# A change to a kernel

A Trainium2 kernel in raw Bass. Each change is traced through the code before it is run; then its result is given, and at the end why.

## The inputs

From the reference program:

~~~python
kernel_name = 'mk_early_fusion_d1_tok_img1024_r4_02913f'
~~~

The reference program's inputs, by name, type and shape:

~~~text
x: float32 [8, 256, 256, 3]
txt: float32 [8, 128, 256]
L0_tok_ccm: float32 [3, 3]
L0_tok_ccm_bias: float32 [3]
L0_tok_shifts: float32 [3, 16]
L0_tok_slopes: float32 [3, 16]
L0_tok_conv_w: float32 [3, 1]
L0_tok_conv_b: float32 [1]
L0_attn_W_DKV: float32 [256, 64]
L0_attn_W_UK: float32 [64, 256]
L0_attn_W_UV: float32 [64, 256]
L0_attn_W_UQ: float32 [256, 256]
L0_attn_W_O: float32 [256, 256]
L0_ffn_router_w: float32 [256, 8]
L0_ffn_w1: float32 [8, 256, 1024]
L0_ffn_w2: float32 [8, 1024, 256]
L0_ffn_bias: float32 [1, 1, 256]
~~~

## The kernel

This version passes the check below. Parts that the changes do not touch are left out, as marked.

~~~python
from collections import namedtuple
from contextlib import ExitStack
import numpy as np
import concourse.bass as bass
from concourse import mybir
F32 = mybir.dt.float32
F32R = mybir.dt.float32r
BF16 = mybir.dt.bfloat16
I32 = mybir.dt.int32
U32 = mybir.dt.uint32
ALU = mybir.AluOpType
ACT = mybir.ActivationFunctionType
AX_X = mybir.AxisListType.X
P = 128
B = 8
NT = 3
T = NT * P
DIM = 256
KC = DIM // P
LAT = 64
HEADS = 16
HD = DIM // HEADS
HALF = HEADS // 2
CH = 3
PTS = 16
E = 8
TOPK = 2
FFN = 1024
FC = FFN // P
TILES = B * NT
CAP = TILES * P // E
CT = CAP // P
SLOTS = TOPK * E * CAP
EPS = 1e-5
SCALE = 1.0 / np.sqrt(HD)
MASKED = -1.0e30
Q_PARTS = (0, 0, 0, 1, 1, 2)
K_PARTS = (0, 1, 2, 0, 1, 0)
MROW = len(Q_PARTS) * HD
MPARTS = 2
SROWS = MROW + MPARTS
GH = 4
BANK_TILES = ((0, 2), (1,))
NW = KC * FFN
TOKENS = B * T
OUT_ROWS = TOKENS + P
ROW = DIM + 4
ROUTER_STEPS = 29
RANK_STEP = 24
FAR = float(1 << 20)
NPRM = 9 + 3 + 48 + 48 + 3 + 1 + DIM
MAT_UK = KC * P + KC * DIM
MAT_WO = MAT_UK + 2 * DIM
NMAT = MAT_WO + KC * DIM + KC * E
Programs = namedtuple("Programs", "sync gpsimd tensor scalar vector")
def rows_to_all(ap, n):
    return bass.AP(tensor=ap.tensor, offset=ap.offset, ap=[[0, P], [1, n]])
def build(nc, x, txt, params, mats, w1, w2, out):
    slot_rows = nc.dram_tensor("slot_rows", [SLOTS, ROW], F32, kind="Internal").ap()
    with ExitStack() as ctx:
        def sb(name, shape, dt=F32):
            return ctx.enter_context(nc.sbuf_tensor(name, shape, dt))
        def sem(name):
            return ctx.enter_context(nc.semaphore(name))
        banks = [ctx.enter_context(nc.psum_tensor(f"bank{i}", [P, 512], F32)) for i in range(2)]
        s_bank = ctx.enter_context(nc.psum_tensor("s_bank", [P, 3, 512], F32))
        t_bank = ctx.enter_context(nc.psum_tensor("t_bank", [P, 3, 512], F32))
# ... lines 68 to 75 left out
        with ExitStack() as attention:
            def lent(name, shape, dt=F32):
                return attention.enter_context(nc.sbuf_tensor(name, shape, dt))
# ... lines 79 to 82 left out
        def _(sp):
            before.sync(sp)
            behind.sync(sp)
        @block.gpsimd
        def _(pool):
            before.gpsimd(pool)
            behind.gpsimd(pool)
        @block.tensor
        def _(pe):
            before.tensor(pe)
            behind.tensor(pe)
        @block.scalar
        def _(act):
            before.scalar(act)
            behind.scalar(act)
        @block.vector
        def _(dve):
            before.vector(dve)
            behind.vector(dve)
def front(nc, common, lent, wr, w_in, routed, x, txt, params, mats, w1, w2, slot_rows, out):
    ident, banks, s_bank, t_bank, buf, sem = common
    sent, sent_last, res_out = routed
    IT = NT - 1
    W = DIM
    KE = TOPK * E
    NG = 2
    FIRST, LAST = -1, 2 * B + 4
    def live(b):
        return 0 <= b < B
    def turn_live(n):
        return 0 <= n < 2 * B
    def late(b):
        return 2 <= b < B
# ... lines 116 to 141 left out
    rw = mat[:, MAT_WO + KC * DIM:NMAT].rearrange("p (c e) -> p c e", c=KC)
    xin = [wr[q][:, 0:CH * IT * W].rearrange("p (c j w) -> p c j w", j=IT, c=CH) for q in range(2)]
    acc = wr[0][:, IT * W * CH:NW].rearrange("p (j w) -> p j w", j=IT)
    stats = buf("stats", [P, NT, 6])
    mv = buf("mv", [P, NT, 2])
    ve = buf("ve", [P, NT])
    rstd = buf("rstd", [P, NT])
    ckvT = buf("ckvT", [P, T])
    mx = buf("mx", [P, NG, NT, GH])
    ms = buf("ms", [P, NG, NT, MPARTS, GH], BF16)
    mT = buf("mT", [MPARTS * GH, NG, T], BF16)
    rs = buf("rs", [P, NG, NT, GH])
    tri = buf("tri", [P, P], BF16)
    ones = buf("ones", [P, P], BF16)
    iota_i = buf("iota_i", [P, TOPK, E], I32)
    base_i = buf("base_i", [P, TOPK, E], I32)
    iota_e = buf("iota_e", [P, TOPK, E])
    base = buf("base", [P, TOPK, E])
    token = buf("token", [P, TILES + 1], I32)
    empty = buf("empty", [P, 1, ROW])
    stats2 = buf("stats2", [P, NT, 6])
    mv2 = buf("mv2", [P, NT, 2])
    ve2 = buf("ve2", [P, NT])
    rstd2 = buf("rstd2", [P, NT])
    row = [buf(f"row{q}", [P, NT, ROW]) for q in range(2)]
    rowT = buf("rowT", [P, KC, T])
    logits = buf("logits", [P, NT, E])
    top = buf("top", [P, NT, 8])
    top_i = buf("top_i", [P, NT, 8], U32)
    top_f = buf("top_f", [P, NT, TOPK])
    shifted = buf("shifted", [P, NT, E])
    expd = buf("expd", [P, NT, E])
    ssum = buf("ssum", [P, NT])
    rsum = buf("rsum", [P, NT])
    etop = buf("etop", [P, NT, TOPK])
    oh = buf("oh", [P, NT, TOPK, E])
    ohb = buf("ohb", [P, NT, KE], BF16)
    seen = buf("seen", [P, NT + 1, KE], BF16)
    pick = buf("pick", [P, NT, TOPK, E])
    ranked = buf("ranked", [P, NT, TOPK, E])
    rank = buf("rank", [P, NT, TOPK])
    first = buf("first", [P, NT, TOPK])
    full = buf("full", [P, NT, TOPK])
    slot_f = buf("slot_f", [P, NT, TOPK])
    slot_i = [buf(f"slot_i{q}", [P, NT, TOPK], I32) for q in range(2)]
    qs = [[lent(f"qs{q}{h}", [SROWS, HALF, T], BF16) for h in range(2)] for q in range(2)]
    ks = [[lent(f"ks{q}{h}", [SROWS, HALF, T], BF16) for h in range(2)] for q in range(2)]
    pt = lent("pt", [P, 4, 2, 2 * T])
    vb = [lent(f"vb{q}", [P, NT, HEADS, 32]) for q in range(2)]
    g = lent("g", [P, CH, IT, W])
    r = lent("r", [P, CH, IT, W])
    xn = lent("xn", [P, NT, DIM])
    xnT = lent("xnT", [P, KC, T])
    cx = lent("cx", [P, NG, T])
# ... lines 196 to 268 left out
    rank_ps = sem("rank_ps")
    slot_done = sem("slot_done")
    res_done = sem("res_done")
    res_last = sem("res_last")
    C = banks[1]
    OVER = 2 * B
    M = [banks[0], t_bank[:, 2, :]]
    M_b = banks[0][:, :].bitcast(BF16)
    NL = len(Q_PARTS) + len(K_PARTS)
    AT = (0, T + P, T)
    PIECES = 4
    def logit_bank(b):
        return C[:, T:T + NT * E] if b < B - 2 else s_bank[:, 0, 0:NT * E]
    def rank_bank(b):
        return C[:, T:T + NT * KE] if b < B - 2 else s_bank[:, 1, 0:NT * KE]
    def project_bank(b, k):
        if k == 0:
            return M[1]
        return s_bank[:, 2, :] if b == B - 1 else M[0]
    def rows_bank(b, c):
        return M[1] if b == B - 1 and c else M[0]
    EARLY = 2
    EARLY_ORDER = (((0, 0), (1, 0), (2, 0), (0, 1), (1, 1), (3, 0), (0, 2), (1, 2), (2, 1), (3, 1), (2, 2), (3, 2)),
                   tuple((k, i) for half in ((0, 1), (2, 3)) for i in range(3) for k in half))
    EARLY_BANKS = (("s0", "s1", "s2", "t0"), (1, "C", 1, "C"))
    def ahead(n, p, place):
        b = n // 2 + (2 if n % 2 else 1)
        i = 2 * p + place + (-3 if n % 2 else 5)
        return (b, *divmod(i, 3)) if late(b) and 0 <= i < 12 else None
    def bank_of(key):
        if key == "C":
            return C
        return M[key] if key in (0, 1) else (s_bank if key[0] == "s" else t_bank)[:, int(key[1]), :]
    def qk_step(b, k, stage):
        return 12 * b + (EARLY_ORDER[b].index((k, stage)) if b < EARLY else 3 * k + stage) + 1
    def part_made(b, k, stage):
        if b == 0:
            mine = [(kk, i) for kk, i in EARLY_ORDER[0] if kk % 2 == k % 2]
            return (part_dve if k % 2 else part_sb), mine.index((k, stage)) + 1
        return part_sb, qk_step(b, k, stage) - 6
    def part_key(b, k):
        return EARLY_BANKS[b][k] if b < EARLY else 1
    def stack_count(b, half):
        return 16 * (NL * (b + 1) - (len(K_PARTS) if half == 0 else 0))
    def stack(queue, b, k, stage, landed=None):
        half, s = k // 2, k % 2
        dst = (ks if s else qs)[b % 2][half]
        queue.wait_ge(*part_made(b, k, stage))
        if b >= 2 and stage == 0:
            queue.wait_ge(t_ready, 12 * (2 * (b - 2) + half + 1))
        for at, piece in enumerate(K_PARTS if s else Q_PARTS):
            if piece == stage:
                queue.dma_start(dst[at:MROW:len(Q_PARTS)], part[k][stage][:, :]).then_inc(landed or stack_in[half], 16)
    def sync(sp):
        def load_x(b):
            if b >= 2:
                sp.wait_ge(g_step, 6 * (b - 2) + 6)
            sp.dma_start(xin[b % 2].rearrange("p c j w -> p (c j w)"), x[b]).then_inc(x_in[b % 2], 16)
        def empty_rows(i):
            if i == 0:
                sp.wait_ge(empty_made, 3)
                sp.dma_start(out[TOKENS:OUT_ROWS, :], empty[:, 0, 0:DIM]).then_inc(zeroed, 16)
            share = SLOTS // P // PIECES
            flat = slot_rows.rearrange("(a p) d -> p a d", p=P)
            sp.dma_start(flat[:, i * share:(i + 1) * share, :],
                         empty[:, :, :].to_broadcast([P, share, ROW])).then_inc(zeroed, 16)
        def store(b):
            if b < B - 1:
                sp.wait_ge(res_done, NT * (b + 1))
            else:
                sp.wait_ge(res_last, 1)
            sp.dma_start(out[b * T:(b + 1) * T, :].rearrange("(t p) d -> p t d", p=P),
                         hid[:, b, :, :]).then_inc(res_out, 16)
# ... lines 342 to 385 left out
    def gpsimd(pool):
# ... lines 387 to 390 left out
        pool.affine_select(out=ident[:, :], in_=ident[:, :], compare_op=ALU.not_equal, fill=1.0, base=0,
                           pattern=[[-1, P]], channel_multiplier=1).then_inc(consts, 1)
        pool.wait_ge(consts, 4)
        pool.tensor_copy(ident_b[:, :], ident[:, :]).then_inc(consts, 1)
# ... lines 395 to 398 left out
        pool.affine_select(out=minus_b[:, :], in_=minus_b[:, :], compare_op=ALU.not_equal, fill=-1.0, base=0,
                           pattern=[[-1, P]], channel_multiplier=1).then_inc(masks, 1)
        pool.affine_select(out=mask_q[:, :], in_=mask_q[:, :], compare_op=ALU.is_ge, fill=MASKED, base=0,
                           pattern=[[-1, P]], channel_multiplier=1).then_inc(masks, 1)
        pool.wait_ge(prm_in, 16)
        pool.tensor_scalar(minus_s[:, :], shift_t.rearrange("p (c n) -> p c n", c=CH)[:, :, 0], -1.0, None,
                           ALU.mult).then_inc(shifts_made, 1)
        for c in range(CH):
            pool.tensor_scalar(curve_w[:, c * PTS:(c + 1) * PTS], slope_t[:, c * PTS:(c + 1) * PTS],
                               conv_t[:, c:c + 1], None, ALU.mult).then_inc(curve_made, 1)
        pool.memset(empty[:, :, :], 0.0).then_inc(empty_made, 1)
        pool.iota(token[:, :], pattern=[[P, TILES + 1]], base=0, channel_multiplier=1).then_inc(empty_made, 1)
        pool.wait_ge(empty_made, 2)
        pool.tensor_copy(empty[:, 0, DIM:DIM + 1].bitcast(I32), token[:, TILES:TILES + 1]).then_inc(empty_made, 1)
        pool.wait_ge(empty_made, 3)
        for q in range(2):
            pool.memset(vb[q][:, :, :, HD:2 * HD], 1.0).then_inc(ones_made, 1)
        pool.wait_ge(ones_made, 2)
        def rstds(b):
            pool.wait_ge(var_done, NT * b + NT)
            pool.tensor_tensor(ve[:, :], mv[:, :, 1], eps_t[:, :], ALU.add).then_inc(ve_done, 1)
            pool.wait_ge(ve_done, b + 1)
            pool.tensor_tensor(rstd[:, :], ve[:, :], neg_half[:, :], ALU.pow).then_inc(rstd_done, 1)
        def rstds2(b):
            pool.wait_ge(var2_done, NT * b + NT)
            pool.tensor_tensor(ve2[:, :], mv2[:, :, 1], eps_t[:, :], ALU.add).then_inc(ve2_done, 1)
            pool.wait_ge(ve2_done, b + 1)
            pool.tensor_tensor(rstd2[:, :], ve2[:, :], neg_half[:, :], ALU.pow).then_inc(rstd2_done, 1)
        def residual(b, t):
            pool.wait_ge(row_done, (NT + 1) * b + NT + 1)
            pool.tensor_tensor(hid[:, b, t, :], hid[:, b, t, :], bias, ALU.add).then_inc(res_done, 1)
        def send(b, i):
            q, (k, t) = b % 2, divmod(i, NT)
            pool.indirect_dma_start(
                out=slot_rows, out_offset=bass.IndirectOffsetOnAxis(ap=slot_i[q][:, t, k:k + 1], axis=0),
                in_=row[q][:, t, :], in_offset=None, bounds_check=SLOTS - 1,
                oob_is_err=False).then_inc(sent_last if b == B - 1 and k else sent[q], 16)
        def clip(n, p, unit):
            pool.wait_ge(exp_done, 3 * (4 * n + p) + unit + 1)
            if unit == 1:
                blocks = pt[:, p, :, AT[1]:AT[1] + P]
            else:
                blocks = pt[:, p, unit // 2, 0:AT[1]].rearrange("p (i c) -> p i c", c=P)[:, 0:4:3, :]
            pool.affine_select(out=blocks, in_=blocks, compare_op=ALU.is_ge, fill=0.0, base=0,
                               pattern=[[0, 2], [1, P]], channel_multiplier=-1).then_inc(clipped, 1)
        rstds(0)
        pool.memset(tri[:, :], 1.0).then_inc(routes_ready, 1)
        pool.memset(ones[:, :], 1.0).then_inc(routes_ready, 1)
        pool.memset(seen[:, :, :], 0.0).then_inc(routes_ready, 1)
        pool.iota(iota_i[:, :, :], pattern=[[0, TOPK], [1, E]], base=0,
                  channel_multiplier=0).then_inc(routes_ready, 1)
        pool.iota(base_i[:, :, :], pattern=[[E * CAP, TOPK], [CAP, E]], base=0,
                  channel_multiplier=0).then_inc(routes_ready, 1)
        for q in range(2):
            pool.memset(row[q][:, :, DIM + 1 + TOPK:ROW], 0.0).then_inc(routes_ready, 1)
        pool.wait_ge(routes_ready, 7)
        pool.affine_select(out=tri[:, :], in_=tri[:, :], compare_op=ALU.is_gt, fill=0.0, base=0,
                           pattern=[[1, P]], channel_multiplier=-1).then_inc(routes_ready, 1)
        pool.tensor_copy(iota_e[:, :, :], iota_i[:, :, :]).then_inc(routes_ready, 1)
        pool.tensor_copy(base[:, :, :], base_i[:, :, :]).then_inc(routes_ready, 1)
        for i in range(3):
            stack(pool, 0, 1, i, stack_soft)
        rstds(1)
        for n in range(FIRST, LAST):
            b, odd = n // 2, n % 2
            for p in range(4):
                for unit in range(3):
# ... lines 466 to 471 left out
                if odd:
                    if p == 1 and live(b - 2):
                        if b == 2:
                            pool.wait_ge(zeroed, 16 * (PIECES + 1))
                        pool.wait_ge(slot_done, b - 1)
                        send(b - 2, 0)
                    if p == 2 and live(b - 2):
# ... lines 479 to 492 left out
    def tensor(pe):
        last = {}
        def scores(n, p, grp):
# ... lines 496 to 507 left out
            for i in range(2):
                h = 2 * p + i
                for j in BANK_TILES[grp]:
                    dst, w = s_region(s_bank, j, i)
                    pe.matmul(dst, q[0:MROW, h, j * P:(j + 1) * P], k[0:MROW, h, 0:w], start=True, stop=False)
                    mm = pe.matmul(dst[:, j * P:(j + 1) * P], ident_b[:, :], mask_q[:, :], start=False, stop=True)
            mm.then_inc(s_ready, 1)
        def shifted_scores(n, p, unit):
            b, half = n // 2, n % 2
# ... lines 517 to 528 left out
            for h, j, col in (((2 * p, 0, 0), (2 * p, 2, T)), ((2 * p, 1, 0), (2 * p + 1, 1, 2 * P)),
                              ((2 * p + 1, 0, 0), (2 * p + 1, 2, T)))[unit]:
                w = T - j * P
                mm = pe.matmul(bank[:, col:col + w], k[:, h, j * P:(j + 1) * P], q[:, h, j * P:T], start=True, stop=True)
            mm.then_inc(t_ready, 1)
        def maxima(n, grp):
            G = NG * n + grp
            pe.wait_ge(m_part, MPARTS * (G + 1))
            take(0, mT_sb, G + 1)
            for j in range(NT):
                mm = pe.transpose(M_b[0:MPARTS * GH, j * P:(j + 1) * P],
                                  ms[:, grp, j, :, :].rearrange("p a h -> p (a h)"), ident_b[:, :])
            mm.then_inc(mT_ps, 1)
        def release(bank):
            for done, value in last.get(bank, ()):
                pe.wait_ge(done, value)
        def take(bank, reader, count):
            release(bank)
            last[bank] = [(reader, count)]
        def join(bank, reader, count):
            last[bank].append((reader, count))
        def values(n, grp):
            G = NG * n + grp
# ... lines 552 to 556 left out
            for j in range(NT):
                for i in range(GH):
                    src = pt[:, 2 * grp + i // 2, i % 2, :]
                    mm = pe.matmul(C[32 * i:32 * i + 32, j * P:T], vb[b % 2][:, j, half * HALF + grp * GH + i, :],
                                   src[:, AT[j]:AT[j] + T - j * P], start=(j == 0), stop=(j == NT - 1))
            mm.then_inc(pv_done, 1)
        def contexts_back(n, grp, beside):
            G = NG * n + grp
            pe.wait_ge(cx_sb, G + 1)
            if beside:
                join("C", cxn_done, G + 1)
            else:
                take("C", cxn_done, G + 1)
            for j in range(NT):
                mm = pe.transpose(C[:, j * P:(j + 1) * P], cx[:, grp, j * P:(j + 1) * P], ident[:, :])
            mm.then_inc(cxT_ps, 1)
        def contexts_out(n, bank):
            pe.wait_ge(cxn_done, NG * n + NG)
            take(bank, cn_sb, n + 1)
            for j in range(NT):
                mm = pe.transpose(M[bank][:, j * P:(j + 1) * P], cxn[n % 2][:, j, :], ident[:, :])
            mm.then_inc(cnT_ps, 1)
        def project(b, k):
            pe.wait_ge(cn_sb, 2 * b + 2)
            take(1 if k == 0 else "last" if b == B - 1 else 0, hid_add, 2 * b + k + 1)
            dst = project_bank(b, k)
            for at, t in enumerate((0, 1) if k == 0 else (2,)):
                for c in range(KC):
                    mm = pe.matmul(dst[:, at * DIM:(at + 1) * DIM], cn[:, c, t * P:(t + 1) * P], wo[:, c, :],
                                   start=(c == 0), stop=(c == KC - 1))
            mm.then_inc(wo_ps, 1)
        def tokens_back(b, c, bank):
            pe.wait_ge(xn_done, NT * b + NT)
            take(bank, xnT_sb, KC * b + c + 1 if b else KC)
            for t in range(NT):
                mm = pe.transpose(M[bank][:, t * P:(t + 1) * P], xn[:, t, c * P:(c + 1) * P], ident[:, :])
            mm.then_inc(xnT_ps, 1)
        def latents(b, bank):
            pe.wait_ge(xnT_sb, KC * b + KC)
            take(bank, ckv_sb, b + 1)
            for c in range(KC):
                mm = pe.matmul(bank_of(bank)[:, 0:T], dkv[:, c, :], xnT[:, c, :], start=(c == 0), stop=(c == KC - 1))
            mm.then_inc(ckv_ps, 1)
        def query_key(b, k, stage):
            half, s = k // 2, k % 2
# ... lines 602 to 613 left out
            else:
                pe.wait_ge(*part_made(b, k, stage - 1))
                mm = pe.matmul(dst, minus_b[:, :], part[k][stage - 1][:, :], start=False, stop=True,
                               skip_group_check=True)
            mm.then_inc(qk_ps, 1)
        def token_values(b, i, bank):
            take(bank, v_sb, 2 * b + i + 1)
            for at, t in enumerate((0, 1) if i == 0 else (2,)):
                mm = pe.matmul(M[bank][:, at * DIM:(at + 1) * DIM], ckvT[:, t * P:(t + 1) * P], uv[:, :],
                               start=True, stop=True)
            mm.then_inc(v_ps, 1)
        def rows_back(b, c):
            pe.wait_ge(row_done, (NT + 1) * b + NT)
            take(1 if b == B - 1 and c else 0, rowT_sb, KC * b + c + 1)
            for t in range(NT):
                mm = pe.transpose(rows_bank(b, c)[:, t * P:(t + 1) * P], row[b % 2][:, t, c * P:(c + 1) * P], ident[:, :])
            mm.then_inc(rowT_ps, 1)
        def route_key(b):
            return "C" if b < B - 2 else "late"
        def router(b):
            pe.wait_ge(rowT_sb, KC * b + KC)
            take(route_key(b), step, ROUTER_STEPS * b + 1)
            dst = logit_bank(b)
            for t in range(NT):
                for c in range(KC):
                    mm = pe.matmul(dst[:, t * E:(t + 1) * E], rowT[:, c, t * P:(t + 1) * P], rw[:, c, :],
                                   start=(c == 0), stop=(c == KC - 1))
            mm.then_inc(log_ps, 1)
        def ranks(b):
            if b == 0:
                pe.wait_ge(routes_ready, 10)
            pe.wait_ge(oh_done, b + 1)
            take(route_key(b), step, ROUTER_STEPS * b + RANK_STEP)
            for t in range(NT):
                dst = rank_bank(b)[:, t * KE:(t + 1) * KE]
                pe.matmul(dst, tri[:, :], ohb[:, t, :], start=True, stop=False)
                mm = pe.matmul(dst, ones[:, :], seen[:, t, :], start=False, stop=True)
            mm.then_inc(rank_ps, 1)
        def turning(count):
            for _ in range(count):
                pe.matmul(t_bank[:, 1, 0:P], ident_b[:, :], ident_b[:, :], start=True, stop=True)
        pe.wait_ge(consts, 5)
        pe.wait_ge(masks, 4)
        pe.wait_ge(relu_done, CH)
        turning(64)
        for c in range(KC):
            tokens_back(0, c, c)
        pe.wait_ge(mats_in, 16)
        pe.wait_ge(prepared, 1)
        latents(0, "C")
        for k, stage in EARLY_ORDER[0]:
            query_key(0, k, stage)
# ... lines 666 to 765 left out
    def scalar(act):
# ... lines 767 to 774 left out
        def exps(n, p, unit):
            at = 3 * (4 * n + p) + unit
            if unit == 0 and p % 2 == 0 and n:
                act.wait_ge(pv_done, NG * (n - 1) + p // 2 + 1)
            act.wait_ge(t_ready, at + 1)
            bank = t_bank[:, at % 2, :]
            if unit == 1:
                ins = act.activation(pt[:, p, :, AT[1]:2 * T], bank.rearrange("p (i c) -> p i c", i=2), ACT.Exp)
            else:
                ins = act.activation(pt[:, p, unit // 2, 0:AT[1]], bank, ACT.Exp)
            ins.then_inc(exp_done, 1)
        def maxima(n, grp):
            act.wait_ge(mT_ps, NG * n + grp + 1)
            if n:
                act.wait_ge(m_in[grp], 16 * MPARTS * n)
            act.activation(mT[:, grp, :], M_b[0:MPARTS * GH, 0:T], ACT.Copy).then_inc(mT_sb, 1)
        def max_rows(n, grp):
            act.wait_ge(mT_sb, NG * n + grp + 1)
            for a in range(MPARTS):
                act.dma_start(qs[(n // 2) % 2][n % 2][MROW + a:MROW + a + 1, grp * GH:(grp + 1) * GH, :],
                              mT[a * GH:(a + 1) * GH, grp, :]).then_inc(m_in[grp], 16)
        def contexts(n, grp):
            G = NG * n + grp
            act.wait_ge(pv_done, G + 1)
            if G >= 2:
                act.wait_ge(cxT_ps, G - 1)
            act.activation(cx[:, grp, :], C[:, 0:T], ACT.Copy).then_inc(cx_sb, 1)
        def contexts_out(n, bank):
            act.wait_ge(cnT_ps, n + 1)
            if n >= 2:
                act.wait_ge(wo_ps, 2 * (n // 2))
            act.activation(cn[:, n % 2, :], M[bank][:, 0:T], ACT.Copy).then_inc(cn_sb, 1)
        def colours(b, d):
            if d == 0:
                act.wait_ge(prm_in, 16)
                act.wait_ge(x_in[b % 2], 16 * (b // 2 + 1))
                if b:
                    act.wait_ge(tok_done, b)
            act.activation(g[:, d, :, :], xin[b % 2][:, 0, :, :], ACT.Identity, bias=cbias[:, d:d + 1],
                           scale=ccm_t[:, d:d + 1]).then_inc(g_base, 1)
        def relus(b, c):
            if b == 0:
                act.wait_ge(shifts_made, 1)
            act.wait_ge(g_step, 6 * b + 4 + c)
            if b:
                act.wait_ge(tok_done, b)
            act.activation(r[:, c, :, :], g[:, c, :, :], ACT.Relu, bias=minus_s[:, c:c + 1]).then_inc(relu_done, 1)
        def tokens_back(b, c, bank):
            act.wait_ge(xnT_ps, KC * b + c + 1)
            act.activation(xnT[:, c, :], M[bank][:, 0:T], ACT.Copy).then_inc(xnT_sb, 1)
        def latents(b, bank):
            act.wait_ge(ckv_ps, b + 1)
            act.activation(ckvT[:, :], bank_of(bank)[:, 0:T], ACT.Copy).then_inc(ckv_sb, 1)
        def query_key(b, k, stage):
            act.wait_ge(qk_ps, qk_step(b, k, stage))
            if b:
                act.wait_ge(stack_in[k // 2], stack_count(b - 1, k // 2))
                if b == 1 and k == 1:
                    act.wait_ge(stack_soft, 16 * len(K_PARTS))
            act.activation(part[k][stage][:, :], bank_of(part_key(b, k))[:, 0:T],
                           ACT.Copy).then_inc(part_sb, 1)
        def token_values(b, i, bank):
            act.wait_ge(v_ps, 2 * b + i + 1)
            if b >= 2:
                act.wait_ge(pv_done, 4 * (b - 1))
            tiles = slice(0, 2) if i == 0 else slice(2, 3)
            src = M[bank][:, 0:(2 - i) * DIM].rearrange("p (t h d) -> p t h d", h=HEADS, d=HD)
            act.activation(vb[b % 2][:, tiles, :, 0:HD], src, ACT.Copy).then_inc(v_sb, 1)
        def rows_back(b, c):
            act.wait_ge(rowT_ps, KC * b + c + 1)
            act.activation(rowT[:, c, :], rows_bank(b, c)[:, 0:T], ACT.Copy).then_inc(rowT_sb, 1)
        def gates(b):
            act.wait_ge(shift_done, b + 1)
            act.activation(expd[:, :, :], shifted[:, :, :], ACT.Exp).then_inc(gate_exp, 1)
# ... lines 849 to 936 left out
    def vector(dve):
        steps = [0]
        def then(ins, last=True):
            steps[0] += 1
            ins.then_inc(step, 1)
            if last:
                dve.wait_ge(step, steps[0])
        def maxima(n, p, grp):
            dve.wait_ge(s_ready, 2 * (4 * n + p) + grp + 1)
            for j in BANK_TILES[grp]:
                ins = dve.tensor_reduce(mx[:, p // 2, j, 2 * (p % 2):2 * (p % 2) + 2], pair_region(s_bank, j),
                                        AX_X, ALU.max)
            ins.then_inc(s_read, 1)
        def split_high(n, grp):
            G = NG * n + grp
            dve.wait_ge(s_read, 2 * (4 * n + 2 * grp + 2))
            if G >= 2:
                dve.wait_ge(mT_ps, G - 1)
            dve.tensor_copy(ms[:, grp, :, 0, :], mx[:, grp, :, :]).then_inc(m_part, 1)
        def split_low(n, grp):
            dve.wait_ge(m_part, MPARTS * (NG * n + grp) + 1)
            dve.tensor_tensor(ms[:, grp, :, 1, :], mx[:, grp, :, :], ms[:, grp, :, 0, :],
                              ALU.subtract).then_inc(m_part, 1)
        def reciprocals(n, grp):
            dve.wait_ge(cxT_ps, NG * n + grp + 1)
            sums = C[:, 0:T].rearrange("p (j h c) -> p j h c", j=NT, h=GH)[:, :, :, HD]
            dve.reciprocal(rs[:, grp, :, :], sums).then_inc(rs_done, 1)
        def normalise(n, grp):
            dve.wait_ge(rs_done, NG * n + grp + 1)
            if n >= 2:
                dve.wait_ge(cnT_ps, n - 1)
            src = C[:, 0:T].rearrange("p (j h c) -> p j h c", j=NT, h=GH)[:, :, :, 0:HD]
            dst = cxn[n % 2][:, :, grp * GH * HD:(grp + 1) * GH * HD].rearrange("p j (h c) -> p j h c", c=HD)
            by = rs[:, grp, :, :].rearrange("p j (h o) -> p j h o", o=1).to_broadcast([P, NT, GH, HD])
            dve.tensor_tensor(dst, src, by, ALU.mult).then_inc(cxn_done, 1)
        def residual(b, k):
            dve.wait_ge(wo_ps, 2 * b + k + 1)
            tiles = slice(0, 2) if k == 0 else slice(2, 3)
            src = project_bank(b, k)[:, 0:(2 - k) * DIM].rearrange("p (t d) -> p t d", d=DIM)
            dve.tensor_tensor(hid[:, b, tiles, :], hid[:, b, tiles, :], src, ALU.add).then_inc(hid_add, 1)
        def colours(b, i):
            c, d = 1 + i // CH, i % CH
            if c == 1:
                dve.wait_ge(g_base, CH * b + d + 1)
            else:
                dve.wait_ge(g_step, 6 * b + d + 1)
            dve.scalar_tensor_tensor(out=g[:, d, :, :], in0=xin[b % 2][:, c, :, :],
                                     scalar=ccm_t[:, c * CH + d:c * CH + d + 1], in1=g[:, d, :, :],
                                     op0=ALU.mult, op1=ALU.add).then_inc(g_step, 1)
        def curve(b, channels=range(CH)):
            for c in channels:
                dve.wait_ge(relu_done, CH * b + c + 1)
                if c == 0:
                    dve.tensor_scalar(acc, r[:, 0, :, :], curve_w[:, 0:1], convb_t[:, 0:1],
                                      ALU.mult, ALU.add).then_inc(acc_step, 1)
                else:
                    dve.wait_ge(acc_step, CH * b + c)
                    dve.scalar_tensor_tensor(out=acc, in0=r[:, c, :, :],
                                             scalar=curve_w[:, c * PTS:c * PTS + 1], in1=acc,
                                             op0=ALU.mult, op1=ALU.add).then_inc(acc_step, 1)
        def curve_rest(b):
            dve.wait_ge(acc_step, CH * b + CH)
            dve.sem_inc(passed, 1)
            with dve.If(more_points):
                with dve.Fori(1, PTS) as i:
# ... lines 1002 to 1005 left out
                    for c in range(CH):
                        dve.wait_ge(more_step, done + CH + c)
                        dve.scalar_tensor_tensor(out=acc, in0=r[:, c, :, :],
                                                 scalar=curve_w[:, bass.ds(c * PTS + i, 1)], in1=acc,
                                                 op0=ALU.mult, op1=ALU.add).then_inc(more_step, 1)
                    dve.wait_ge(more_step, done + 2 * CH)
                    dve.sem_inc(passed, 1)
            dve.tensor_scalar(hid[:, b, 0:IT, :], acc, 0.0, 1.0, ALU.max, ALU.min).then_inc(tok_done, 1)
        def norms(b):
            if b < 2:
                dve.wait_ge(text_in[b], 16)
            dve.bn_stats(stats[:, NT - 1, :], hid[:, b, NT - 1, :]).then_inc(ln_step, 1)
            dve.wait_ge(tok_done, b + 1)
            for t in range(IT):
                dve.bn_stats(stats[:, t, :], hid[:, b, t, :]).then_inc(ln_step, 1)
        def variances(b):
            dve.wait_ge(ln_step, NT * b + NT)
            if b:
                dve.wait_ge(xn_done, NT * b)
            for t in range(NT):
                dve.bn_aggr(mv[:, t, :], stats[:, t, :]).then_inc(var_done, 1)
        def scaled(b):
            dve.wait_ge(rstd_done, b + 1)
            if b:
                dve.wait_ge(xnT_ps, KC * b)
            for t in range(NT):
                dve.tensor_scalar(xn[:, t, :], hid[:, b, t, :], mv[:, t, 0:1], rstd[:, t:t + 1],
                                  ALU.subtract, ALU.mult).then_inc(xn_done, 1)
        def norms2(b):
            dve.wait_ge(hid_add, 2 * b + 2)
            for t in range(NT):
                dve.bn_stats(stats2[:, t, :], hid[:, b, t, :]).then_inc(ln2_step, 1)
        def variances2(b):
            dve.wait_ge(ln2_step, NT * b + NT)
            if b:
                dve.wait_ge(row_done, (NT + 1) * b)
            for t in range(NT):
                dve.bn_aggr(mv2[:, t, :], stats2[:, t, :]).then_inc(var2_done, 1)
        def scaled2(b):
            q = b % 2
            dve.wait_ge(rstd2_done, b + 1)
            if b >= 2:
                dve.wait_ge(sent[q], 16 * NT * TOPK * (b // 2))
            for t in range(NT):
                dve.tensor_scalar(row[q][:, t, 0:DIM], hid[:, b, t, :], mv2[:, t, 0:1], rstd2[:, t:t + 1],
                                  ALU.subtract, ALU.mult).then_inc(row_done, 1)
            dve.tensor_copy(row[q][:, :, DIM:DIM + 1].bitcast(I32),
                            token[:, NT * b:NT * b + NT].rearrange("p (t o) -> p t o", o=1)).then_inc(row_done, 1)
        def choose(b):
            steps[0] = ROUTER_STEPS * b
            dve.wait_ge(log_ps, b + 1)
            then(dve.tensor_copy(logits[:, :, :], logit_bank(b).rearrange("p (t e) -> p t e", t=NT)))
            for t in range(NT):
                then(dve.max(top[:, t, :], logits[:, t, :]), t == NT - 1)
            dve.tensor_tensor(shifted[:, :, :], logits[:, :, :], top[:, :, 0:1].to_broadcast([P, NT, E]),
                              ALU.subtract).then_inc(shift_done, 1)
            for t in range(NT):
                then(dve.max_index(top_i[:, t, :], top[:, t, :], logits[:, t, :]), False)
        def keep_ranks(b):
            dve.wait_ge(rank_ps, b + 1)
            then(dve.tensor_tensor(ranked[:, :, :, :],
                                   rank_bank(b).rearrange("p (t k e) -> p t k e", t=NT, k=TOPK),
                                   oh[:, :, :, :], ALU.mult), False)
            assert steps[0] == ROUTER_STEPS * b + RANK_STEP, steps[0]
            then(dve.tensor_copy(seen[:, 0, :], seen[:, NT, :]))
        def mark(b):
            dve.wait_ge(step, steps[0])
            then(dve.tensor_copy(top_f[:, :, :], top_i[:, :, 0:TOPK]))
            for c in range(TOPK):
                then(dve.tensor_tensor(oh[:, :, c, :], iota_e[:, 0:1, :].to_broadcast([P, NT, E]),
                                       top_f[:, :, c:c + 1].to_broadcast([P, NT, E]), ALU.is_equal), c == 1)
            then(dve.tensor_copy(ohb[:, :, :], oh[:, :, :, :].rearrange("p t k e -> p t (k e)")))
            for t in range(NT):
                ins = dve.tensor_tensor(seen[:, t + 1, :], seen[:, t, :], ohb[:, t, :], ALU.add)
                if t < NT - 1:
                    then(ins)
                else:
                    ins.then_inc(oh_done, 1)
        def weigh(b):
            q = b % 2
            dve.wait_ge(gate_exp, b + 1)
            then(dve.tensor_reduce(ssum[:, :], expd[:, :, :], AX_X, ALU.add), False)
            for c in range(TOPK):
                then(dve.tensor_tensor(pick[:, :, c, :], oh[:, :, c, :], expd[:, :, :], ALU.mult), c == 1)
            then(dve.reciprocal(rsum[:, :], ssum[:, :]), False)
            then(dve.tensor_reduce(etop[:, :, :], pick[:, :, :, :], AX_X, ALU.add))
            then(dve.tensor_tensor(row[q][:, :, DIM + 1:DIM + 1 + TOPK], etop[:, :, :],
                                   rsum[:, :].rearrange("p (t o) -> p t o", o=1).to_broadcast([P, NT, TOPK]),
                                   ALU.mult), False)
            for t in range(NT):
                then(dve.tensor_tensor(pick[:, t, :, :], base[:, :, :], oh[:, t, :, :], ALU.mult), t == NT - 1)
            then(dve.tensor_reduce(first[:, :, :], pick[:, :, :, :], AX_X, ALU.add), False)
        def place(b):
            q = b % 2
            then(dve.tensor_reduce(rank[:, :, :], ranked[:, :, :, :], AX_X, ALU.add))
            then(dve.tensor_scalar(full[:, :, :], rank[:, :, :], float(CAP), FAR, ALU.is_ge, ALU.mult), False)
            then(dve.tensor_tensor(slot_f[:, :, :], rank[:, :, :], first[:, :, :], ALU.add))
            then(dve.tensor_tensor(slot_f[:, :, :], slot_f[:, :, :], full[:, :, :], ALU.add))
            if b >= 2:
                dve.wait_ge(sent[q], 16 * NT * TOPK * (b // 2))
            dve.tensor_copy(slot_i[q][:, :, :], slot_f[:, :, :]).then_inc(slot_done, 1)
            assert steps[0] == ROUTER_STEPS * (b + 1), steps[0]
        def tokens_back(b, c, bank):
            dve.wait_ge(xnT_ps, KC * b + c + 1)
            dve.tensor_copy(xnT[:, c, :], M[bank][:, 0:T]).then_inc(xnT_sb, 1)
        def keys(b, k, stage):
            dve.wait_ge(qk_ps, qk_step(b, k, stage))
            dve.tensor_copy(part[k][stage][:, :], bank_of(part_key(b, k))[:, 0:T]).then_inc(part_dve, 1)
        def last_residual(b):
            dve.wait_ge(row_done, (NT + 1) * b + NT + 1)
            dve.tensor_tensor(hid[:, b, :, :], hid[:, b, :, :],
                              bias.rearrange("p (o d) -> p o d", o=1).to_broadcast([P, NT, DIM]),
                              ALU.add).then_inc(res_last, 1)
        dve.wait_ge(prm_in, 16)
        dve.tensor_reduce(flag_f[:, 0:1], slope_t[0:1, :].rearrange("p (c n) -> p c n", c=CH)[:, :, 1:PTS],
                          mybir.AxisListType.XY, ALU.max, apply_absolute_value=True).then_inc(passed, 1)
        dve.wait_ge(passed, 1)
        dve.tensor_scalar(flag_i[:, :], flag_f[:, 0:1], 0.0, None, ALU.not_equal).then_inc(passed, 1)
# ... lines 1124 to 1127 left out
        dve.wait_ge(mats_in, 16)
        dve.tensor_scalar(uq, uq, float(SCALE), None, ALU.mult).then_inc(prepared, 1)
        dve.wait_ge(curve_made, CH)
        curve(0)
# ... lines 1132 to 1221 left out
def s_region(bank, j, i):
    w = (j + 1) * P
    if j == 2:
        return bank[:, i, 0:w], w
    if j == 1:
        return bank[:, 2, i * w:(i + 1) * w], w
    return bank[:, i, T:T + P], w
def pair_region(bank, j):
    w = (j + 1) * P
    if j == 2:
        return bank[:, 0:2, 0:w]
    if j == 1:
        return bank[:, 2, :].rearrange("p (i c) -> p i c", i=2)
    return bank[:, 0:2, T:T + P]
def weight_layouts(w1, w2, e):
    return w1[e].rearrange("(c p) f -> p c f", p=P), w2[e].rearrange("(c p) d -> p c d", p=P)
def experts(nc, common, wr, w_in, routed, w1, w2, slot_rows, out):
    ident, banks, s_bank, t_bank, buf, sem = common
    sent, sent_last, res_out = routed
    U = TOPK * E
    NX = 4
# ... lines 1243 to 1265 left out
    NH = len(h_banks)
    x_banks = s_bank[:, 0:KC, 0:CAP]
    y_banks = [banks[0][:, 0:DIM], banks[1][:, 0:DIM], s_bank[:, KC, 0:DIM]]
    ROWS_AT = 4
    PIECE = 256
    PIECES = [slice(at, at + PIECE) for at in range(0, NW, PIECE)]
    def steps(u):
        return FC * u
    def last_in_bank(u, f):
        if f >= NH:
            return steps(u) + f - NH
        return steps(u - 1) + max(g for g in range(FC) if g % NH == f % NH)
    def rows_of(dram, u):
        return dram.rearrange("(s t p) d -> s p t d", t=CT, p=P)[(u % TOPK) * E + u // TOPK]
    def sync(sp):
        def load_rows(u):
            sp.dma_start(xr[u % NX][:, :, :], rows_of(slot_rows, u)).then_inc(x_in[u % NX], 16)
        def load_weights(e, i):
            w = weight_layouts(w1, w2, e)[i]
            sp.wait_ge(w_split[i], 2 * e)
            sp.dma_start(wr[i][:, :].rearrange("p (c f) -> p c f", f=w.shape[2]), w).then_inc(w_in[i], 16)
# ... lines 1287 to 1317 left out
        def add_rows(u):
            pool.wait_ge(y_sb, CT * (u + 1))
            if u:
                pool.wait_ge(added, 16 * CT * u)
            else:
                pool.wait_ge(res_out, 16 * B)
            for t in range(CT):
                pool.indirect_dma_start(
                    out=out, out_offset=bass.IndirectOffsetOnAxis(
                        ap=xr[u % NX][:, t, DIM:DIM + 1].bitcast(I32), axis=0),
                    in_=yo[u % TOPK][:, t, :], in_offset=None, bounds_check=OUT_ROWS - 1,
                    compute_op=ALU.add).then_inc(added, 16)
# ... lines 1330 to 1343 left out
        def rows(u):
            act.wait_ge(x_ps, u + 1)
            if u >= 2:
                act.wait_ge(h_ps, steps(u - 1))
            act.activation(xh[u % TOPK][:, :, :], x_banks, ACT.Copy).then_inc(xh_done, 1)
        def hidden(u, f):
            at = steps(u) + f
            act.wait_ge(h_ps, at + 1)
            act.activation(hh[:, f, :], h_banks[f % NH], ACT.Gelu_apprx_tanh)
            if at >= 2:
                act.wait_ge(hl_done, at - 1)
            act.activation(h[f % 2][:, :], h_banks[f % NH], ACT.Gelu_apprx_tanh).then_inc(gelu_done, 1)
        def results(u):
            k = u % TOPK
            if u >= TOPK:
                act.wait_ge(added, 16 * CT * (u - 1))
            for t in range(CT):
                act.wait_ge(y_ps, CT * u + t + 1)
                act.activation(yo[k][:, t, :], y_banks[t], ACT.Copy,
                               scale=xr[u % NX][:, t, DIM + 1 + k:DIM + 2 + k]).then_inc(y_sb, 1)
        def first_high(i):
            act.wait_ge(w_in[i], 16)
            for half in range(2):
                cols = slice(half * NW // 2, (half + 1) * NW // 2)
                act.activation(wh[i][0][:, cols], wr[i][:, cols], ACT.Copy).then_inc(w_first[i], 1)
# ... lines 1369 to 1383 left out
    def vector(dve):
        def rows(u):
            dve.wait_ge(xh_done, u + 1)
            dve.tensor_tensor(xl[u % TOPK][:, :, :], x_banks, xh[u % TOPK][:, :, :].bitcast(F32),
                              ALU.subtract).then_inc(xl_done, 1)
        def hidden(u, f):
            at = steps(u) + f
            dve.wait_ge(gelu_done, at + 1)
            dve.tensor_tensor(hl[:, f, :], h[f % 2][:, :], hh[:, f, :].bitcast(F32),
                              ALU.subtract).then_inc(hl_done, 1)
        for half in range(2):
            cols = slice(half * NW // 2, (half + 1) * NW // 2)
            dve.wait_ge(w_first[0], half + 1)
            dve.tensor_tensor(wl[0][0][:, cols], wr[0][:, cols], wh[0][0][:, cols].bitcast(F32),
                              ALU.subtract).then_inc(w_split[0], 1)
        rows(0)
        rows(1)
        for f in range(FC):
            hidden(0, f)
        for u in range(U):
            for f in range(FC):
                if u + 1 < U:
                    hidden(u + 1, f)
                if u + 2 < U and f == ROWS_AT:
                    rows(u + 2)
    def tensor(pe):
        def transpose_rows(u):
            rows = xr[u % NX]
            pe.wait_ge(x_in[u % NX], 16 * (u // NX + 1))
            if u:
                pe.wait_ge(xl_done, u)
            for t in range(CT):
                for c in range(KC):
                    m = pe.transpose(s_bank[:, c, t * P:(t + 1) * P], rows[:, t, c * P:(c + 1) * P], ident[:, :])
            m.then_inc(x_ps, 1)
# ... lines 1419 to 1459 left out
_TOK = ("ccm", "ccm_bias", "shifts", "slopes", "conv_w", "conv_b")
def laid_out(inputs):
    def by_rows(a, cols=None):
        a = np.asarray(a)
        rows = KC * P
        wide = np.zeros((rows, cols or a.shape[1]), a.dtype)
        wide[:a.shape[0], :a.shape[1]] = a
        return wide.reshape(KC, P, -1).transpose(1, 0, 2).reshape(P, -1)
    def of(name):
        return np.asarray(inputs[f"L0_{name}"])
    x = np.asarray(inputs["x"]).reshape(B, NT - 1, P, DIM, CH).transpose(0, 2, 4, 1, 3).reshape(B, P, -1)
    params = np.concatenate([of(f"tok_{n}").ravel() for n in _TOK] + [of("ffn_bias").ravel()])
    def by_depth(a):
        return a.reshape(-1, 2, HALF, HD).transpose(0, 1, 3, 2).reshape(-1, DIM)
# ... lines 1474 to 1478 left out
def kernel(**inputs):
    import concourse.bacc as _bacc
    from concourse.bass_utils import run_bass_kernel_spmd as _run
    nc = _bacc.Bacc("TRN2", target_bir_lowering=False, num_devices=1)
    arrays, args = {}, []
    for name, data in laid_out(inputs).items():
        a = np.ascontiguousarray(data)
        arrays[f"in_{name}"] = a
        args.append(nc.dram_tensor(f"in_{name}", a.shape, mybir.dt.from_np(a.dtype), kind="ExternalInput").ap())
    out = nc.dram_tensor("out", (OUT_ROWS, DIM), F32, kind="ExternalOutput").ap()
    build(nc, *args, out)
    return _run(nc, [arrays], core_ids=[0]).results[0]["out"][:TOKENS].reshape(B, T, DIM)
~~~

## The check

Each version is built for the chip and then run in the instruction-level simulator with its race detector on. The run must end, and the outputs must be finite and agree with the reference within bounds. A version can fail by a data race, a semaphore race, a deadlock, NaN or inf, wrong values, a read of memory that it has not written, or a refusal by the build. The simulator fills memory that was never written with NaN and refuses most reads of bytes that still belong to an earlier tile.

## Change 1, to the kernel above

~~~diff
--- before.py
+++ after.py
@@ -45,8 +45,8 @@
 TOKENS = B * T
 OUT_ROWS = TOKENS + P
 ROW = DIM + 4
-ROUTER_STEPS = 29
-RANK_STEP = 24
+ROUTER_STEPS = 19
+RANK_STEP = 14
 FAR = float(1 << 20)
 NPRM = 9 + 3 + 48 + 48 + 3 + 1 + DIM
 MAT_UK = KC * P + KC * DIM
@@ -154,9 +154,9 @@
     tri = buf("tri", [P, P], BF16)
     ones = buf("ones", [P, P], BF16)
     iota_i = buf("iota_i", [P, TOPK, E], I32)
-    base_i = buf("base_i", [P, TOPK, E], I32)
+    base_i = buf("base_i", [P, NT, TOPK], I32)
     iota_e = buf("iota_e", [P, TOPK, E])
-    base = buf("base", [P, TOPK, E])
+    base = buf("base", [P, NT, TOPK])
     token = buf("token", [P, TILES + 1], I32)
     empty = buf("empty", [P, 1, ROW])
     stats2 = buf("stats2", [P, NT, 6])
@@ -173,11 +173,9 @@
     expd = buf("expd", [P, NT, E])
     ssum = buf("ssum", [P, NT])
     rsum = buf("rsum", [P, NT])
-    etop = buf("etop", [P, NT, TOPK])
-    oh = buf("oh", [P, NT, TOPK, E])
-    ohb = buf("ohb", [P, NT, KE], BF16)
-    seen = buf("seen", [P, NT + 1, KE], BF16)
-    pick = buf("pick", [P, NT, TOPK, E])
+    ohb = buf("ohb", [P, NT, TOPK, E], BF16)
+    chosen = buf("chosen", [P, TOPK, E])
+    seen = buf("seen", [P, TOPK, E], BF16)
     ranked = buf("ranked", [P, NT, TOPK, E])
     rank = buf("rank", [P, NT, TOPK])
     first = buf("first", [P, NT, TOPK])
@@ -447,7 +445,7 @@
         pool.memset(seen[:, :, :], 0.0).then_inc(routes_ready, 1)
         pool.iota(iota_i[:, :, :], pattern=[[0, TOPK], [1, E]], base=0,
                   channel_multiplier=0).then_inc(routes_ready, 1)
-        pool.iota(base_i[:, :, :], pattern=[[E * CAP, TOPK], [CAP, E]], base=0,
+        pool.iota(base_i[:, :, :], pattern=[[0, NT], [E * CAP, TOPK]], base=0,
                   channel_multiplier=0).then_inc(routes_ready, 1)
         for q in range(2):
             pool.memset(row[q][:, :, DIM + 1 + TOPK:ROW], 0.0).then_inc(routes_ready, 1)
@@ -639,6 +637,8 @@
                     mm = pe.matmul(dst[:, t * E:(t + 1) * E], rowT[:, c, t * P:(t + 1) * P], rw[:, c, :],
                                    start=(c == 0), stop=(c == KC - 1))
             mm.then_inc(log_ps, 1)
+        def flat(marks):
+            return marks.rearrange("p k e -> p (k e)")
         def ranks(b):
             if b == 0:
                 pe.wait_ge(routes_ready, 10)
@@ -646,8 +646,10 @@
             take(route_key(b), step, ROUTER_STEPS * b + RANK_STEP)
             for t in range(NT):
                 dst = rank_bank(b)[:, t * KE:(t + 1) * KE]
-                pe.matmul(dst, tri[:, :], ohb[:, t, :], start=True, stop=False)
-                mm = pe.matmul(dst, ones[:, :], seen[:, t, :], start=False, stop=True)
+                pe.matmul(dst, tri[:, :], flat(ohb[:, t, :, :]), start=True, stop=False)
+                for earlier in range(t):
+                    pe.matmul(dst, ones[:, :], flat(ohb[:, earlier, :, :]), start=False, stop=False)
+                mm = pe.matmul(dst, ones[:, :], flat(seen[:, :, :]), start=False, stop=True)
             mm.then_inc(rank_ps, 1)
         def turning(count):
             for _ in range(count):
@@ -1057,53 +1059,46 @@
             then(dve.tensor_copy(logits[:, :, :], logit_bank(b).rearrange("p (t e) -> p t e", t=NT)))
             for t in range(NT):
                 then(dve.max(top[:, t, :], logits[:, t, :]), t == NT - 1)
-            dve.tensor_tensor(shifted[:, :, :], logits[:, :, :], top[:, :, 0:1].to_broadcast([P, NT, E]),
+            dve.tensor_tensor(shifted[:, :, :], top[:, :, :], top[:, :, 0:1].to_broadcast([P, NT, E]),
                               ALU.subtract).then_inc(shift_done, 1)
             for t in range(NT):
                 then(dve.max_index(top_i[:, t, :], top[:, t, :], logits[:, t, :]), False)
-        def keep_ranks(b):
-            dve.wait_ge(rank_ps, b + 1)
-            then(dve.tensor_tensor(ranked[:, :, :, :],
-                                   rank_bank(b).rearrange("p (t k e) -> p t k e", t=NT, k=TOPK),
-                                   oh[:, :, :, :], ALU.mult), False)
-            assert steps[0] == ROUTER_STEPS * b + RANK_STEP, steps[0]
-            then(dve.tensor_copy(seen[:, 0, :], seen[:, NT, :]))
         def mark(b):
             dve.wait_ge(step, steps[0])
             then(dve.tensor_copy(top_f[:, :, :], top_i[:, :, 0:TOPK]))
             for c in range(TOPK):
-                then(dve.tensor_tensor(oh[:, :, c, :], iota_e[:, 0:1, :].to_broadcast([P, NT, E]),
-                                       top_f[:, :, c:c + 1].to_broadcast([P, NT, E]), ALU.is_equal), c == 1)
-            then(dve.tensor_copy(ohb[:, :, :], oh[:, :, :, :].rearrange("p t k e -> p t (k e)")))
-            for t in range(NT):
-                ins = dve.tensor_tensor(seen[:, t + 1, :], seen[:, t, :], ohb[:, t, :], ALU.add)
-                if t < NT - 1:
+                ins = dve.tensor_tensor(ohb[:, :, c, :], iota_e[:, 0:1, :].to_broadcast([P, NT, E]),
+                                        top_f[:, :, c:c + 1].to_broadcast([P, NT, E]), ALU.is_equal)
+                if c < TOPK - 1:
                     then(ins)
                 else:
                     ins.then_inc(oh_done, 1)
         def weigh(b):
             q = b % 2
             dve.wait_ge(gate_exp, b + 1)
-            then(dve.tensor_reduce(ssum[:, :], expd[:, :, :], AX_X, ALU.add), False)
-            for c in range(TOPK):
-                then(dve.tensor_tensor(pick[:, :, c, :], oh[:, :, c, :], expd[:, :, :], ALU.mult), c == 1)
-            then(dve.reciprocal(rsum[:, :], ssum[:, :]), False)
-            then(dve.tensor_reduce(etop[:, :, :], pick[:, :, :, :], AX_X, ALU.add))
-            then(dve.tensor_tensor(row[q][:, :, DIM + 1:DIM + 1 + TOPK], etop[:, :, :],
+            then(dve.tensor_reduce(ssum[:, :], expd[:, :, :], AX_X, ALU.add))
+            then(dve.reciprocal(rsum[:, :], ssum[:, :]))
+            then(dve.tensor_tensor(row[q][:, :, DIM + 1:DIM + 1 + TOPK], expd[:, :, 0:TOPK],
                                    rsum[:, :].rearrange("p (t o) -> p t o", o=1).to_broadcast([P, NT, TOPK]),
                                    ALU.mult), False)
-            for t in range(NT):
-                then(dve.tensor_tensor(pick[:, t, :, :], base[:, :, :], oh[:, t, :, :], ALU.mult), t == NT - 1)
-            then(dve.tensor_reduce(first[:, :, :], pick[:, :, :, :], AX_X, ALU.add), False)
+            then(dve.scalar_tensor_tensor(out=first[:, :, :], in0=top_f[:, :, :], scalar=float(CAP), in1=base[:, :, :],
+                                          op0=ALU.mult, op1=ALU.add), False)
+        def keep_ranks(b):
+            dve.wait_ge(rank_ps, b + 1)
+            then(dve.tensor_tensor(ranked[:, :, :, :],
+                                   rank_bank(b).rearrange("p (t k e) -> p t k e", t=NT, k=TOPK),
+                                   ohb[:, :, :, :], ALU.mult))
+            assert steps[0] == ROUTER_STEPS * b + RANK_STEP, steps[0]
         def place(b):
             q = b % 2
             then(dve.tensor_reduce(rank[:, :, :], ranked[:, :, :, :], AX_X, ALU.add))
             then(dve.tensor_scalar(full[:, :, :], rank[:, :, :], float(CAP), FAR, ALU.is_ge, ALU.mult), False)
             then(dve.tensor_tensor(slot_f[:, :, :], rank[:, :, :], first[:, :, :], ALU.add))
-            then(dve.tensor_tensor(slot_f[:, :, :], slot_f[:, :, :], full[:, :, :], ALU.add))
             if b >= 2:
                 dve.wait_ge(sent[q], 16 * NT * TOPK * (b // 2))
-            dve.tensor_copy(slot_i[q][:, :, :], slot_f[:, :, :]).then_inc(slot_done, 1)
+            dve.tensor_tensor(slot_i[q][:, :, :], slot_f[:, :, :], full[:, :, :], ALU.add).then_inc(slot_done, 1)
+            then(dve.tensor_reduce(chosen[:, :, :], ohb.rearrange("p t k e -> p k e t"), AX_X, ALU.add))
+            then(dve.tensor_tensor(seen[:, :, :], seen[:, :, :], chosen[:, :, :], ALU.add))
             assert steps[0] == ROUTER_STEPS * (b + 1), steps[0]
         def tokens_back(b, c, bank):
             dve.wait_ge(xnT_ps, KC * b + c + 1)
~~~

### Trace

1. Hunks in order.
 - Constants: `ROUTER_STEPS` 29→19, `RANK_STEP` 24→14.
 - Buffers: `base_i`, `base` become [P, NT, TOPK]. `etop`, `oh`, `pick` go. `ohb` becomes [P, NT, TOPK, E] BF16, `chosen` is new in F32, `seen` shrinks to [P, TOPK, E] BF16.
 - GpSimd: the `base_i` iota pattern.
 - PE: `flat`, and extra `ones` matmuls in `ranks`.
 - DVE: `shifted` is taken from `top`; `mark`, `weigh`, `keep_ranks` and `place` are rewritten around `step`, `oh_done`, `slot_done`.

2. Does the step arithmetic match the constants? `choose` sets `steps[0] = ROUTER_STEPS * b` and counts one copy, three `max`, three `max_index`: 7. `mark` counts `top_f` (8) and the c=0 compare (9); c=1 increments `oh_done` instead. `weigh` counts `ssum` 10, `rsum` 11, the gate write 12, `first` 13. `keep_ranks` counts `ranked`: 14 = RANK_STEP. `place` counts `rank` 15, `full` 16, `slot_f` 17, `chosen` 18, `seen` 19 = ROUTER_STEPS. The calling lines of `vector` are left out. The old numbers (7, 13, 23, then 24 asserted in `keep_ranks`, 29) imply the order choose, mark, weigh, keep_ranks, place, and the new numbers need that same order. For b=0 the ends are 14 and 19; b=4: 90 and 95; b=7: 147 and 152. Both asserts hold.

3. PE waits on `step`: `take(route_key(b), step, ROUTER_STEPS * b + 1)` is met by the logits copy, and `ROUTER_STEPS * b + RANK_STEP` by the read of `rank_bank(b)`. Only `then` on DVE increments `step`, and before the logits copy of batch b+1 the final `then` of `place` has waited for every earlier increment. Each value therefore has one meaning.

4. Is the iota still right? CAP = 24·128/8 = 384 and E·CAP = 3072. Pattern `[[0, NT], [E * CAP, TOPK]]` fills [P, 3, 2] with 0 and 3072. `base` copies an equal shape. `routes_ready` still runs through five increments, two row memsets (7), then three more (10). The memset `seen[:, :, :]` still fits its rank of three.

5. `shifted` subtracts `top[:, :, 0:1]` from `top[:, :, :]`: [P, 3, 8] against E = 8. The last `max` waits for step 4, so `top` has landed. `top` holds all eight logits in descending order, so the exponentials sum as before, up to addition order, and `expd[:, :, 0:TOPK]` holds those of the two chosen experts. Equal logits give equal exponentials, so ties do not alter the gates.

6. `mark`: `dve.wait_ge(step, steps[0])` collects the `max_index` results, and `top_f` is waited for. The c=0 compare is waited for before c=1, which raises `oh_done`; once PE sees b+1, both halves of `ohb` are complete. Could this overwrite `ohb` while PE still reads batch b−1? `keep_ranks(b-1)` waited `rank_ps`, raised by the last matmul of `ranks(b-1)`, and the Trainium skill's tensor engine page states that matmuls finish in program order. That closes it. The DVE's own reads of `ohb` ended in waited steps 14 and 18.

7. `ranks`: for t=0 tri·ohb0 + ones·seen; t=1 adds ones·ohb0; t=2 adds ones·ohb0 and ones·ohb1. Old `seen[:, t, :]` held the earlier batches plus the earlier tiles, so the sums agree. Each 16-column group starts with `start=True`. By the skill's PSUM page that clears bits over the whole bank, leaving data; earlier groups t are already finished, so nothing that still has to accumulate there belongs to this sequence. `flat` merges contiguous k and e, giving a [P, 16] bf16 operand beside bf16 `tri` and `ones`. Bank choice and the release points do not move.

8. Does `seen` change under PE? It is written in `place(b)`, after `rank_ps` b+1 was waited for in `keep_ranks`. `ranks(b+1)` waits `oh_done` b+2, raised by an instruction issued after `then` has waited for that write. The first read of `seen`, by PE, follows `routes_ready` ≥ 10; DVE's first read follows `rank_ps`, hence also the memset. Per-partition counts reach at most 24 here, exact in bf16.

9. `weigh`: `ssum` and `rsum` are each waited for before use. `expd` comes after `gate_exp`. The gate write and `first` are unwaited, but the wait for step 14 needs all fourteen increments, so both have landed before `place` and before `slot_done`. Likewise ACT cannot overwrite `expd` early, since the next `shift_done` comes after. `first` = top_f·384 + base equals the old selected base. Whether DVE waits for `iota_e` and `base` lies in the left-out lines; both reads stay in the same functions as before.

10. `keep_ranks` has one PSUM operand and one bf16 SBUF operand, which meets the one-PSUM-input rule. `ranked` is now waited for, so `rank` reads settled data.

11. `place`: the wait for step 17 also covers `full` at 16. The sum goes to `slot_i` as I32; the values are integers of at most about 2^20 + 12000, exact in fp32. The `sent[q]` wait still precedes that write. `slot_f` and `full` are next written a batch later, after DVE step waits; VectorE is strict FIFO on the skill's pages, and later completed steps lie between.

12. Is `chosen` legal? `ohb.rearrange("p t k e -> p k e t")` gives [P, 2, 8, 3], reduced along the free axis into [P, 2, 8] F32, so no bf16 accumulator. Dim 0 stays the partition. It calls `rearrange` on the buffer without brackets; the interface allows tensors to be rearranged, though the binding of `buf` is left out, so a small build risk stays. Steps 18 and 19 are each waited for.

13. Stale names: no printed line still uses `oh`, `etop` or `pick`. Space shrinks.

14. No fault follows from the printed lines. The riskiest new access is PE reading `ohb` three tiles deep while DVE later rewrites it; `dve.wait_ge(rank_ps, b + 1)` closes that. The forecast is a pass, with the bare `ohb.rearrange` as the remaining doubt.

Verdict before the run: it passes the check (chance of passing: 88 in 100).

### Result

The version passed the check. It also gave the right result on a Trainium2 chip.

## Why change 1 passed

A near version was refused by the build:

~~~text
ValueError: Not accumulating in float32! This might be a precision bug. Fix or silence `with nc.allow_low_precision(reason=...):`
  line 98, in build: @block.vector
  line 100, in _: before.vector(dve)
  line 1172, in vector: place(b - 2)
  line 1100, in place: then(dve.tensor_reduce(chosen[:, :, :], ohb.rearrange("p t k e -> p k e t"), AX_X, ALU.add))
~~~

From that version to this one:

~~~diff
--- before.py
+++ after.py
@@ -175,5 +175,5 @@
     rsum = buf("rsum", [P, NT])
     ohb = buf("ohb", [P, NT, TOPK, E], BF16)
-    chosen = buf("chosen", [P, TOPK, E], BF16)
+    chosen = buf("chosen", [P, TOPK, E])
     seen = buf("seen", [P, TOPK, E], BF16)
     ranked = buf("ranked", [P, NT, TOPK, E])
~~~

The place nearest to breaking is the new batch total, `dve.tensor_reduce(chosen[:, :, :], ohb.rearrange("p t k e -> p k e t"), AX_X, ALU.add)`. It adds three one-hot tiles taken from `ohb`, which is BF16. The line that keeps it legal is `chosen = buf("chosen", [P, TOPK, E])`, which names no type: the printed `sb` defaults to `dt=F32`, and `buf`, whose binding is left out, evidently does the same.

The near version differs only in declaring `chosen` BF16. The build stopped at that reduce with "Not accumulating in float32!". The rule comes from the message: an add reduction must accumulate in float32 unless `nc.allow_low_precision` silences it. The BF16 input remains in the version that passed, so the output type decides. The `tensor_tensor` add into BF16 `seen` also remains and is accepted.

The running totals hold as well. A partition adds at most 3 per batch, so `seen` reaches at most 24 over eight batches, exact in bf16. `dve.wait_ge(rank_ps, b + 1)` keeps DVE from changing `seen` or `ohb` while PE reads them, and `oh_done` is raised only after the wait on the earlier `seen` write. The step counts end at 14 and 19, as both asserts require.

The trace in hindsight. The forecast was right. Step 12 decided it: it saw that `chosen` is F32, "so no bf16 accumulator", which is exactly what the near version's refusal turns on. Recounted: 7, 9, 13, 14 and 19 steps; 90 and 95 for b=4; 147 and 152 for b=7; counts up to 24. The result settles the doubt of steps 12 and 14 about the bare `ohb.rearrange`: it builds. It also bears out the call order that step 2 inferred from the step counts for the left-out calling lines, and the readiness of `iota_e` and `base` that step 9 left open.

To carry over. When a change adds a `tensor_reduce` with `ALU.add`, check the declared type of its output buffer: here the build refused a BF16 output and accepted an F32 one with the same BF16 input.
